# A change to a kernel

A Trainium2 kernel in raw Bass. Each change is traced through the code before it is run; then its result is given, and at the end why.

## The inputs

From the reference program:

~~~python
kernel_name = 'mk_gnn_ffn_d1_gnn_r8_21ac81'
~~~

The reference program's inputs, by name, type and shape:

~~~text
x: float32 [6250, 256]
src: int32 [206250]
dst: int32 [206250]
L0_gnn_W1: float32 [256, 256]
L0_gnn_b1: float32 [256]
L0_gnn_W2: float32 [256, 256]
L0_gnn_b2: float32 [256]
L0_ffn_Wr: float32 [256, 8]
L0_ffn_br: float32 [8]
L0_ffn_ln_g: float32 [8, 256]
L0_ffn_ln_b: float32 [8, 256]
L0_ffn_W1: float32 [8, 256, 1024]
L0_ffn_b1: float32 [8, 1024]
L0_ffn_W2: float32 [8, 1024, 256]
L0_ffn_b2: float32 [8, 256]
~~~

## The kernel

This version passes the check below. Parts that the changes do not touch are left out, as marked.

~~~python
import math
from contextlib import ExitStack
import concourse.bass as bass
from concourse import mybir
P = 128
D = 256
KF = D // P
NODES = 6250
BLOCKS = -(-NODES // P)
PAD_NODES = BLOCKS * P
ROWS = PAD_NODES + P
EDGES = 206250
EDGE_TILES = -(-EDGES // P)
# ... lines 14 to 24 left out
ALL_TILES = (2 * PAD_NODES + EXPERTS * (P - 1)) // P
# ... lines 26 to 62 left out
STEP = 2
BANK_ITEMS = 5
SPAN = BANK_ITEMS * STEP
BANKS_ALL = NODES // SPAN
COLS = -(-BANKS_ALL // P)
# ... lines 68 to 80 left out
TAKEN = BLOCKS - DENSE
# ... lines 82 to 92 left out
LAST = [(P * (b + 1) - 1) // SPAN for b in range(DENSE)]
FIRST_AT, FIRST_PARTS = 14, 6
assert FIRST_AT > LAST[0] + 1 and FIRST_AT + FIRST_PARTS < LAST[1] + BANKS
LAG_SUM, SUM_PARTS = 2, 10
LAG_COMBINE, LAG_HIGH, LAG_LOW = 12, 15, 28
X_EACH, X_RING = BLOCKS // X_LOADS, 2
XW_FIRST, XW_EACH = 17, 4
XW_LAST = XW_FIRST + (COLS - 1) * XW_EACH
LATE = BLOCKS - XW_LAST
LOW_LATER = 2
COL_BLOCKS = P * SPAN // P
PARTS = 5
ROW = D + EXPERTS
W_COLS = KF * HIDDEN
# ... lines 107 to 121 left out
assert EARLY % EARLY_TURN == 0 and EARLY_PAIRS % M == 0 and P * (2 * EARLY - 2 * EXPERTS) + 2 * EXPERTS >= PAIR * EARLY_PAIRS
assert (2 * (PAD_NODES - P * EARLY_PAIRS) + EXPERTS * (P - 1)) // P <= 2 * LATE_PAIRS + SINGLES <= LATE_TILES
assert SINGLES >= EXPERTS and 2 * M < SINGLES + 1 and SINGLES <= 2 * M + 1
POOL_HOLDS = 3 * M + 5
assert NODES % SPAN == 0 and BLOCKS % X_LOADS == 0 and P % STEP == 0 and COLS + 2 <= X_LOADS
assert KF * HIDDEN == HB * D and TOP_ENDS[-1] == BLOCKS and VALUES * LATE_TILES <= BANK
assert W_EVERY * (2 * EXPERTS - 1) + 1 < BLOCKS
assert GROUPS * GRP == EDGE_TILES and HTURNS * HRING == GROUPS and TURNS * U == BLOCKS
assert R % LANES == 0 and G < BANKS and ITEMS <= ADJ_ITEMS and ADJ_ITEMS <= ITEM_COLS * P and PAIR_TURNS * M == PAIRS
# ... lines 131 to 135 left out
class Kernel:
# ... lines 137 to 139 left out
    def sb(self, name, shape, dt):
        return self.ctx.enter_context(self.nc.sbuf_tensor(name, shape, dt))
    def dr(self, name, shape, dt):
        return self.nc.dram_tensor(name, shape, dt, kind="Internal").ap()
def local(nc, st, tag=""):
    def banks(name, shape, dt):
        n = -(-shape[1] // BANK) * BANK
        return st.enter_context(nc.psum_tensor(name + tag, [P, n], dt))[0:shape[0], 0:shape[1]]
    sems = []
    def sem(name):
        sems.append(nc.alloc_semaphore(name + tag))
        return sems[-1]
# ... lines 152 to 155 left out
    return lambda name, shape, dt: st.enter_context(nc.sbuf_tensor(name + tag, shape, dt)), banks, sem
# ... lines 157 to 197 left out
    k.take_lane = k.sb("take_lane", [P, len(TAKES), 2], bf16)
    k.ident_h = k.sb("ident_h", [P, P], fp16)
    k.rows_d = [k.dr(f"rows_d{n}", [PAD_NODES, 2 * D], fp16) for n in range(2)]
    k.rows1_out = k.nc.alloc_semaphore("rows1_out")
    k.adj_in = [k.nc.alloc_semaphore(f"adj_in{q}") for q in range(ADJ_RING)]
    k.oh_at = (k.top - SLOTS_R * (P + CELLS2) * 2) // 64 * 64
    k.ring_at = (k.top - ADJ_RING * ADJ_HALF * P * 2) // 64 * 64
    k.adj_ring = nc.alloc_sbuf_tensor_at("adj_ring", [P, ADJ_RING, ADJ_HALF * P], fp16, offset=k.ring_at)
    k.adj = k.dr("adj", [BLOCKS, P, BLOCKS * P], fp16)
def rows_at(n):
# ... lines 208 to 215 stand in the diff
DONE[0] = FIRST_AT + FIRST_PARTS - 1
ENDED = sorted(range(BLOCKS), key=lambda b: (DONE[b], b < DENSE))
PLACE = {b: i for i, b in enumerate(ENDED)}
def load_adj(k, eng, m):
    b, a = m // 2, m % 2 * ADJ_HALF
    n = min(ADJ_HALF, BLOCKS - a)
    eng.dma_start(k.adj_ring[:, m % ADJ_RING, 0:n * P], k.adj[b][:, a * P:(a + n) * P]).then_inc(k.adj_in[m % ADJ_RING], 16)
class Order:
    def __init__(self, taken):
        self.dense = DENSE if taken else BLOCKS
# ... lines 226 to 229 left out
        for g in range(BLOCKS - self.dense):
            end = PARTS * (1 + (g + 1) * (self.dense - 3) // TAKEN) + 1
            items = [i for i, (t, j) in enumerate(TAKES) if t == g]
            for i in items:
                self.takes[i] = begin + (i - items[0]) * (end + 1 - begin) // len(items)
            begin, done[self.dense + g] = end + 1, self.takes[items[-1]]
        self.blocks = sorted(done, key=lambda b: done[b])
        self.place = {b: i for i, b in enumerate(self.blocks)}
# ... lines 238 to 240 left out
        self.end = self.product[-1] + 9
def places(slots, slot):
    return [i for i, s in enumerate(slots) if s == slot]
# ... lines 244 to 259 left out
    if eng.engine not in k.fits_flag:
# ... lines 261 to 269 left out
def build_layer_one(k, gst):
# ... lines 271 to 273 left out
    k.rows = [own("rows0", [P, BLOCKS, 2 * D], fp16), nc.alloc_sbuf_tensor_at("rows1", [P, BLOCKS, 2 * D], fp16, offset=k.top)]
    xs = k.rows[1][:].bitcast(fp32)
    with ExitStack() as st:
        sb, pb, sem = local(nc, st)
        pool_of = k.rows[0][:].bitcast(i32).rearrange("p b d -> p (b d)")
# ... lines 279 to 308 left out
        first = sb("m_first", [P, COLS, BANK_ITEMS], fp32)
# ... lines 310 to 326 left out
        scale_in = sb("m_scale_in", [P, BLOCKS], fp32)
# ... lines 328 to 345 left out
        assert x_odd_at + X_EACH * D * 4 <= k.oh_at + 2 * (SLOTS_R * (P + CELLS2) - ALL_ITEMS)
# ... lines 347 to 356 left out
        assert nc.sbuf_base <= k.oh_at, nc.sbuf_base - k.oh_at
        ps = st.enter_context(nc.psum_tensor("mp", [P, BANKS * BANK], fp32))
        ps_o = [pb(f"mp_o{q}", [P, 2 * D], fp32) for q in range(2)]
        ps_x = [pb(f"mp_x{q}", [P, 2 * D], fp32) for q in range(2)]
        io_done, ones_done, signed_ready, below_ready, le_ready = (sem("m_" + x) for x in ("io", "ones", "signed", "below", "le_n"))
        (ids, step, heads_in, w_in, b_in, signs, tiles_ready, fine, first_ready, lanes_ready, codes_ready, t_done,
         t_copied, deg_ready, turn_ready, deg_t_done, rooted, dinv_ready, long_ready, long_done, fits_ready,
         var_ready, std_done, norm_ready, hi_done, lo_done) = (sem("m_" + x) for x in (
             "ids", "step", "heads_in", "w_in", "b_in", "signs", "tiles", "fine", "first", "lanes", "codes", "t_done",
             "t_copied", "deg", "turn", "deg_t", "rooted", "dinv", "long", "long_done", "fits", "var", "std",
             "norm", "hi", "lo"))
        (cells_ready, lane_ready, cell_ready, bank_done, emptied, looped, summed, half, agg_ready, act_ready,
# ... lines 369 to 376 stand in the diff
        chunk_in = [sem(f"m_chunk{c}") for c in range(COLS)]
        got = [sem(f"m_got{c}") for c in range(COLS)]
        stored = [sem(f"m_stored{q}") for q in range(2)]
        block = st.enter_context(nc.Block())
        ps_n = ps[:, 0:COLS * SPAN]
        ps_l = ps[0:1, BANK:BANK + 1]
        ps_starts = ps[:, 3 * BANK:3 * BANK + TAKEN]
        def bank(n):
            return ps[:, (n % BANKS) * BANK:(n % BANKS + 1) * BANK]
        def slot(n):
            return n % RING_BANKS * BANK_ITEMS
        def ps_late(b):
            return (ps_x[0], ps_x[1], ps_o[1])[(b - XW_LAST) % 3][:, 0:D]
        def dst_blocks(n):
            return sorted({n * SPAN // P, (n * SPAN + SPAN - 1) // P})
        def turned(b):
            g, o = b // X_EACH, b % X_EACH * P
            return xs[:, g * X_EACH:(g + 1) * X_EACH, :].rearrange("p b d -> p (b d)").rearrange(
                "p (c n) -> p c n", c=KF)[:, :, o:o + P]
        def halves(ap):
            return ap.rearrange("p (c n) -> p c n", c=KF)
# ... lines 398 to 407 left out
        def _(sp):
# ... lines 409 to 436 left out
            sp.wait_ge(got[3], 16 * BANK_ITEMS)
            load_x(6)
            sp.wait_ge(got[4], 16 * BANK_ITEMS)
            load_turned(5)
            load_turned(6)
            sp.dma_start(brow[:], k.io["L0_gnn_b1"][None, :].to_broadcast([P, D])).then_inc(b_in, 16)
            for g in range(X_LOADS):
                sp.wait_ge(xt_in[g], 16)
            sp.wait_ge(b_in, 16)
            def together():
# ... lines 447 to 457 stand in the diff
                made = sum(len(rows_at(n)) for n in range(LAST[0] + 1))
                groups = sorted(range(X_LOADS), key=last_row)
                for g in groups:
                    if last_row(g) < made:
                        store_rows(g)
                store_adj(0)
                for g in groups:
                    if last_row(g) >= made:
                        store_rows(g)
                for n in range(STEPS):
# ... lines 468 to 476 left out
                    for b in at_lag(n, LAG_LOW):
                        sp.wait_ge(lo2_done, PLACE[b] + 1)
                        sp.dma_start(k.rows_d[1][b * P:(b + 1) * P, :], k.rows[1][:, b, :]).then_inc(k.rows1_out, 16)
                for q in range(2):
                    sp.wait_ge(stored[q], 16 * ((DENSE + 1 - q) // 2))
                sp.wait_ge(rows0_out, 16 * X_LOADS)
# ... lines 483 to 485 left out
        def _(pool):
# ... lines 487 to 510 left out
            for g in range(TAKEN):
                start = bass.IndirectOffsetOnAxis(ap=take_i[:, g:g + 1], axis=0)
                pool.indirect_dma_start(out=taken[:, g].rearrange("p j k -> p (j k)"), out_offset=None, in_=k.io["edges"],
                                        in_offset=start).then_inc(taken_in, 16)
            pool.wait_ge(taken_in, 16 * TAKEN)
            def loop(b):
                pool.wait_ge(emptied, LAST[b] + 1)
                nc.gpsimd.tensor_tensor(counts[:, b % 2, b, :], counts[:, b % 2, b, :], k.self_loop[:], ALU.add).then_inc(looped, 1)
            def take(i):
                r = i % TAKE_RING
                if i >= TAKE_RING:
# ... lines 522 to 528 stand in the diff
                    for b in range(DENSE):
                        if LAST[b] + 1 == n:
                            loop(b)
                    if n == TAKE_FROM - 12:
                        pool.wait_ge(norm_ready, BLOCKS)
                        pool.wait_ge(rows0_out, 16 * X_LOADS)
                        pool.wait_ge(take_ready, 2)
                    while i is not None and n >= (TAKE_FROM - 12 if i < TAKE_RING else TAKE_AT[i - TAKE_RING]):
                        take(i)
                        i = next(takes, None)
# ... lines 539 to 541 left out
        def _(dve):
# ... lines 543 to 582 left out
            for n, most in enumerate((TAKE_MOST, TAKE_LAST)):
# ... lines 584 to 603 left out
            def table(c):
                dve.wait_ge(got[c], 16 * BANK_ITEMS)
                shape = [P, BANK_ITEMS, P]
                nc.vector.tensor_tensor(code[:, c], rows_d[:, c, :, 0:P], bc(aim[:, c, :, None], shape), ALU.subtract)
# ... lines 608 to 613 left out
            def begin():
                dve.wait_ge(starts_sum, 1)
                link(nc.vector.tensor_copy(starts[:, 0:TAKEN], ps_starts))
                for n, gs in enumerate((slice(0, TAKEN - 1), slice(TAKEN - 1, TAKEN))):
                    nc.vector.tensor_scalar(take_i[:, gs], starts[:, gs], take_at[:, n:n + 1], None, ALU.add).then_inc(starts_ready, 1)
                over = long[:, COLS * BANK_ITEMS:]
                link(nc.vector.tensor_tensor(over, starts[:, 1:], starts[:, 0:TAKEN], ALU.subtract))
# ... lines 621 to 660 left out
            link(nc.vector.tensor_tensor(deg[:, :, :, 1], counted[:, :, :, 1], deg[:, :, :, 0], ALU.subtract))
# ... lines 662 to 666 left out
            def lows(rows):
                for r in rows:
                    dve.wait_ge(hi_done, ROW_PLACE[r] + 1)
                    src = turned(r) if r < XW_LAST else halves(ps_late(r))
                    nc.vector.scalar_tensor_tensor(halves(k.rows[0][:, r, D:2 * D]), src, scale_in[:, r:r + 1],
                                                   halves(k.rows[0][:, r, 0:D]), ALU.mult, ALU.subtract).then_inc(lo_done, 1)
# ... lines 673 to 686 left out
            def low_half(b):
                i = PLACE[b]
                dve.wait_ge(hi2_done, i + 1)
                nc.vector.tensor_tensor(k.rows[1][:, b, D:2 * D], act_in[:, i % 3, :], k.rows[1][:, b, 0:D],
                                        ALU.subtract).then_inc(lo2_done, 1)
            def takes():
                nc.vector.tensor_copy(k.take_src[:], taken.rearrange("p g j k -> p (g j) k")[:, 0:len(TAKES), 0]).then_inc(take_ready, 1)
                for g in range(TAKEN):
                    n = TAKE_MOST if g < TAKEN - 1 else TAKE_LAST
                    a = g * TAKE_MOST
                    coded = nc.vector.tensor_tensor(k.take_lane[:, a:a + n, :], bc(taken[:, g, 0:n, 1:2], [P, n, 2]),
                                                    bc(take_base[:, g:g + 1, None], [P, n, 2]), ALU.subtract)
                coded.then_inc(take_ready, 1)
            def take_one_hots(h, a, m):
                if h >= TAKE_HOTS:
                    dve.wait_ge(take_used, (h - TAKE_HOTS + 1) * TAKE_GROUP)
                else:
                    dve.wait_ge(take_ready, 2)
                o = h % TAKE_HOTS * TAKE_GROUP
                pairs = [P, m, P // 2, 2]
                nc.vector.tensor_tensor(take_oh[:, o:o + m].rearrange("p r (v t) -> p r v t", t=2),
                                        bc(k.lane_b[:].rearrange("p (v t) -> p v t", t=2)[:, None, :, :], pairs),
                                        bc(k.take_lane[:, a:a + m, :][:, :, None, :], pairs), ALU.is_equal).then_inc(take_hot, 1)
            def together():
                dve.wait_ge(b_in, 16)
                for n in range(STEPS):
# ... lines 713 to 727 left out
                    if n == 0:
# ... lines 729 to 732 left out
                        nc.vector.scalar_tensor_tensor(scale_in[:], inv[:], SCALE, rstd[:], ALU.mult, ALU.mult).then_inc(dinv_ready, 1)
                        nc.vector.tensor_scalar(k.dinv_in[:], inv[:], SCALE, None, ALU.mult).then_inc(dinv_ready, 1)
                        nc.vector.tensor_scalar(k.dinv_out[:, 0:DENSE], inv[:, 0:DENSE], 1.0 / (SCALE * COUNT_SCALE), None, ALU.mult)
                        nc.vector.tensor_scalar(k.dinv_out[:, DENSE:], inv[:, DENSE:], 1.0 / SCALE, None, ALU.mult).then_inc(dinv_ready, 1)
                    if n == 1:
                        dve.wait_ge(dinv_ready, 3)
                    if n == 4:
                        dve.wait_ge(taken_in, 16 * TAKEN)
                        takes()
                    lows(rows_at(n - LOW_LATER))
# ... lines 743 to 752 left out
        def _(pe):
            def turn(c):
# ... lines 755 to 757 left out
                for f, (j0, j1) in enumerate(FOLDS):
# ... lines 759 to 771 left out
            def count_below(c):
                pe.wait_ge(signed_ready, c + 1)
                pe.wait_ge(below_ready, c + 1)
                for t, src in enumerate((signed, below)):
# ... lines 776 to 780 left out
            def weigh(*blocks):
                for b in blocks:
                    pe.wait_ge(xt_in[b // X_EACH], 16)
                    if b >= 2:
                        pe.wait_ge(xw_ready, b - 1)
                    for c in range(KF):
                        mm = nc.tensor.matmul(ps_o[b % 2][:, 0:D], turned(b)[:, c, :], w[:, c, :], start=c == 0, stop=c == KF - 1)
# ... lines 788 to 797 left out
            for c in range(1, COLS):
                turn(c)
                count_below(c - 1)
                if c == 4:
                    pe.wait_ge(valued, TAKEN)
# ... lines 803 to 807 left out
            pe.wait_ge(xw_ready, XW_LAST)
# ... lines 809 to 812 left out
            def weigh_late(b):
                pe.wait_ge(xt_in[b // X_EACH], 16)
                if b >= XW_LAST + 3:
                    pe.wait_ge(lo_done, ROW_PLACE[b - 3] + 1)
                for c in range(KF):
                    mm = nc.tensor.matmul(ps_late(b), turned(b)[:, c, :], w[:, c, :], start=c == 0, stop=c == KF - 1)
                mm.then_inc(xw_done, 1)
            def sum_part(b, part, parts):
                q = b % 2
                order = [s for s in ROW_ORDER if s != b] + [b]
                if part == 0:
                    if b >= 2:
# ... lines 825 to 831 stand in the diff
                        pe.wait_ge(looped, b + 1)
                    mm = nc.tensor.matmul(ps_o[q], counts[:, q, s, :], k.rows[0][:, s, :], start=i == 0, stop=i == BLOCKS - 1)
                if part == parts - 1:
                    mm.then_inc(summed, 1)
            def take(i):
                g, j = TAKES[i]
                b, r, h = DENSE + g, i % TAKE_RING, i // TAKE_GROUP
                if j == 0 and g >= 2:
                    pe.wait_ge(agg_ready, PLACE[b - 2] + 1)
                if i % TAKE_GROUP == 0:
                    pe.wait_ge(take_hot, h + 1)
                pe.wait_ge(took_in[r], 16 * (i // TAKE_RING + 1))
                nc.tensor.matmul(ps_sum(b), take_oh[:, h % TAKE_HOTS * TAKE_GROUP + i % TAKE_GROUP, :], took[:, r, :], start=j == 0,
                                 stop=False).then_inc(take_used, 1)
                if i + 1 == len(TAKES) or TAKES[i + 1][0] > g:
                    nc.tensor.matmul(ps_sum(b), k.ident_h[:], k.rows[0][:, b, :], start=False, stop=True).then_inc(summed, 1)
            def together():
                pe.wait_ge(t_copied, copies(COLS - 1))
                for n in range(max(DONE) + 1):
# ... lines 851 to 860 left out
                    if n < LATE:
                        weigh_late(XW_LAST + n)
                    if FIRST_AT <= n < FIRST_AT + FIRST_PARTS:
                        sum_part(0, n - FIRST_AT, FIRST_PARTS)
                    for i, at in enumerate(TAKE_AT):
                        if at == n:
                            take(i)
                    for b in range(1, DENSE):
                        part = n - LAST[b] - LAG_SUM
                        if 0 <= part < SUM_PARTS:
                            sum_part(b, part, SUM_PARTS)
# ... lines 872 to 874 left out
        def _(act):
# ... lines 876 to 893 left out
            def keep(*blocks):
                for b in blocks:
                    act.wait_ge(xw_done, b + 1)
                    nc.scalar.activation(turned(b), halves(ps_o[b % 2][:, 0:D]), ACT.Copy).then_inc(xw_ready, 1)
# ... lines 898 to 906 left out
            for c in range(COLS):
                beside = list(xw_between(c + 1)) if c + 1 < COLS else []
                if c == 4:
                    act.wait_ge(io_done, 8)
                    act.wait_ge(first_ready, COLS)
                    for g in range(TAKEN):
                        a, o = divmod((DENSE + g) * P, P * SPAN)
                        part, j = o // SPAN, o % SPAN // STEP
                        nc.scalar.activation(start_val[:, g:g + 1], first[:, a, j:j + 1], ACT.Copy,
                                             scale=k.ident[:, part:part + 1]).then_inc(valued, 1)
                for f, (j0, j1) in enumerate(FOLDS):
# ... lines 918 to 936 left out
            def empty(n):
# ... lines 938 to 940 left out
                for b in dst_blocks(n):
# ... lines 942 to 945 left out
                    lo, hi = max(b * P, first_dst), min((b + 1) * P, first_dst + SPAN)
                    last = nc.scalar.activation(
                        counts[:, q, :, lo - b * P:hi - b * P].rearrange("p h (a d) -> p h a d", d=STEP),
                        items[:, :, (lo - first_dst) // STEP:(hi - first_dst) // STEP, :], ACT.Copy, scale=COUNT_SCALE)
                last.then_inc(emptied, 1)
            def together():
                for n in range(STEPS):
                    if n < BANKS_D:
                        empty(n)
                    if n == 1:
                        act.wait_ge(dinv_ready, 1)
                    for r in rows_at(n):
                        if r >= XW_LAST:
                            act.wait_ge(xw_done, r + 1)
                        if r == XW_LAST + 8:
                            act.wait_ge(take_ready, 2)
                        nc.scalar.activation(halves(k.rows[0][:, r, 0:D]), turned(r) if r < XW_LAST else halves(ps_late(r)), ACT.Copy,
                                             scale=scale_in[:, r:r + 1]).then_inc(hi_done, 1)
                    for b in at_lag(n, LAG_HIGH):
                        act.wait_ge(act_ready, PLACE[b] + 1)
                        nc.scalar.activation(k.rows[1][:, b, 0:D], act_in[:, PLACE[b] % 3, :], ACT.Copy).then_inc(hi2_done, 1)
            act.wait_ge(fits_ready, 1)
            choose(k, nc.scalar, together)
def build_general_tables(k, gst):
# ... lines 970 to 977 left out
    with ExitStack() as st:
        sb, pb, sem = local(nc, st)
        spare = k.rows[0][:].bitcast(i32).rearrange("p b d -> p (b d)")
        dst = spare[:, 0:EDGE_TILES]
        part = spare[:, 1 * EDGE_TILES:1 * EDGE_TILES + EDGE_TILES]
        hi = sb("t_hi", [P, EDGE_TILES], bf16)
        lo = sb("t_lo", [P, EDGE_TILES], bf16)
# ... lines 985 to 995 left out
        first = sb("t_first", [BLOCK_WINS, BLOCKS], fp32)
# ... lines 997 to 1018 left out
        (dst_in, lo_done, hi_done, groups_done, step, consts, deg_ready, tot_done, root_done, first_ready, first_out,
         all_in, tile_ready, win_ready, win_t_done, win_t_ready, row_out, row_in, lane_ready, cell_ready,
         t_done, t_copied, minus_ready, diff_ready) = (sem("t_" + x) for x in (
             "dst_in", "lo", "hi", "groups", "step", "consts", "deg", "tot", "root", "first", "first_out", "all_in",
             "tile", "win", "win_t", "win_tr", "row_out", "row_in", "lane", "cell", "t_done", "t_copied", "minus", "diff"))
        diff_used = sem("t_diff_used")
        got = [sem(f"t_got{i}") for i in range(4)]
# ... lines 1026 to 1042 left out
        def _(dve):
            def apart():
# ... lines 1045 to 1050 left out
                link(nc.vector.tensor_single_scalar(part[:], dst[:], 7, ALU.arith_shift_right))
                link(nc.vector.tensor_copy(hi[:], part[:]))
                link(nc.vector.tensor_single_scalar(part[:], dst[:], P - 1, ALU.bitwise_and))
                nc.vector.tensor_scalar(minus_lo[:], part[:], -1.0, None, ALU.mult).then_inc(minus_ready, 1)
                link(nc.vector.tensor_copy(lo[:], part[:]))
                def one_hots(n):
                    for r in range(HRING):
                        if not (isinstance(n, int) and n == 0):
                            dve.wait_ge(groups_done, n * HRING + (r + 1 - HRING))
                        nc.vector.tensor_tensor(
                            oh_lo[:, r, DIFFS:], bc(k.lane_b[:, None, :], [P, GRP - DIFFS, P]),
                            bc(lo[:, bass.ds(n * (HRING * GRP) + (r * GRP + DIFFS), GRP - DIFFS)][:, :, None],
                               [P, GRP - DIFFS, P]), ALU.is_equal).then_inc(lo_done, 1)
                        nc.vector.tensor_tensor(
                            oh_hi[:, r], bc(k.lane_b[:, None, 0:BLOCKS], [P, GRP, BLOCKS]),
                            bc(hi[:, bass.ds(n * (HRING * GRP) + r * GRP, GRP)][:, :, None], [P, GRP, BLOCKS]),
# ... lines 1067 to 1084 left out
                link(nc.vector.tensor_tensor(cum[:], cum[:], tot[:], ALU.subtract))
# ... lines 1086 to 1100 left out
                link(nc.vector.tensor_tensor(tile_f[:], k.item_id[:], win[:], ALU.subtract))
# ... lines 1102 to 1106 left out
                for c in range(ITEM_COLS):
# ... lines 1108 to 1115 left out
                    link(nc.vector.tensor_scalar(rows_c[:, s], rows_d[:, s], win8[:, c:c + 1], -1.0, ALU.subtract, ALU.max))
# ... lines 1117 to 1128 left out
                for base, places, waits in PLAN_PARTS:
                    n = len(places)
                    nc.vector.tensor_copy(plan[:, :, base:base + n], items(bank_row)[:, :, places[0]:places[0] + n])
                    for g, r in enumerate(waits):
# ... lines 1133 to 1157 left out
        def _(pool):
            def apart():
# ... lines 1160 to 1165 left out
                for c in range(ITEM_COLS):
                    if c >= 4:
                        pool.wait_ge(cell_ready, c - 3)
                    for rows, name in ((rows_s, "src"), (rows_d, "dst")):
                        pool.indirect_dma_start(
                            out=rows[:, c % 4, :], out_offset=None, in_=k.io[name].rearrange("(t e) -> t e", e=P),
# ... lines 1172 to 1174 left out
        def _(pe):
            def apart():
                def group(n, first=False, last=False):
                    for r in range(HRING):
                        pe.wait_ge(lo_done, n * HRING + r + 1)
# ... lines 1180 to 1196 left out
                for c in range(ITEM_COLS):
                    for j, rows, ready in ((0, rows_l, lane_ready), (1, rows_c, cell_ready)):
# ... lines 1199 to 1201 left out
                        nc.tensor.transpose(ps_t[(2 * c + j) % 4][:], rows[:, c % 4, :], k.ident[:]).then_inc(t_done, 1)
            apart()
def build_general_rows(k):
    nc = k.nc
    xs = k.rows[1][:].bitcast(fp32)
    with ExitStack() as st:
        sb, pb, sem = local(nc, st)
# ... lines 1209 to 1211 left out
        x_in, step, var_ready, root = (sem("g_" + x) for x in ("x_in", "step", "var", "root"))
# ... lines 1213 to 1219 left out
        def _(dve):
# ... lines 1221 to 1225 left out
            def apart():
# ... lines 1227 to 1232 left out
                for b in range(BLOCKS):
                    hi, lo = k.rows[0][:, b, 0:D], k.rows[0][:, b, D:2 * D]
                    link(nc.vector.tensor_scalar(xs[:, b, :], xs[:, b, :], mv[:, b, 0:1], rstd[:, b:b + 1], ALU.subtract, ALU.mult))
                    link(nc.vector.tensor_scalar(xs[:, b, :], xs[:, b, :], k.dinv_in[:, b:b + 1], None, ALU.mult))
                    link(nc.vector.tensor_copy(hi, xs[:, b, :]))
                    link(nc.vector.tensor_tensor(lo, xs[:, b, :], hi, ALU.subtract))
# ... lines 1239 to 1245 left out
def build_general_adjacency(k):
    nc = k.nc
    with ExitStack() as st:
        sb, pb, sem = local(nc, st)
# ... lines 1250 to 1256 left out
        (iota_done, cells_ready, lane_ready, cell_ready, item_done, emptied, zeroed, block_ready, zeros_set, looped, held) = (
            sem("j_" + x) for x in ("iota", "cells", "lane", "cell", "item", "emptied", "zeroed", "block", "zeros", "looped", "held"))
        stored = [sem(f"j_stored{q}") for q in range(2)]
# ... lines 1260 to 1300 left out
        def _(pe):
            regs = [nc.tensor.alloc_register(f"j_plan{m}") for m in range(max(len(b) + len(w) for _, b, w in PLAN_PARTS))]
            def items(i, q, uses, first):
                for base, places, waits in PLAN_PARTS:
# ... lines 1305 to 1308 left out
                    for j, r in enumerate(places):
# ... lines 1310 to 1355 left out
def build_general_layer(k):
    nc = k.nc
    with ExitStack() as st:
        sb_, pb_, sem_ = local(nc, st)
        sb, pb = (lambda name, shape, dt: sb_("s" + name, shape, dt)), (lambda name, shape, dt: pb_("s" + name, shape, dt))
        sem = lambda name: sem_("s" + name)
# ... lines 1362 to 1370 left out
        w_in, summed, half, agg_ready, agg_t_done, agg_copied, h_done, pre_ready, act_ready, hi_done, lo_done = (
            sem("_" + s) for s in ("w_in", "summed", "half", "agg", "agg_t", "agg_copied", "h", "pre", "act", "hi", "lo"))
        adj_in = [sem(f"_adj_in{q}") for q in range(2)]
        block = st.enter_context(nc.Block())
        WEIGHTS = 32
        rows = k.rows[0]
# ... lines 1377 to 1388 left out
        def _(pe):
            def sum_part(b, part):
                q = b % 2
                if part == 0:
# ... lines 1393 to 1395 left out
                for s in range(part * BLOCKS // PARTS, (part + 1) * BLOCKS // PARTS):
                    mm = nc.tensor.matmul(ps_o[q], adj[:, q, s * P:(s + 1) * P], rows[:, s, :], start=s == 0,
                                          stop=s == BLOCKS - 1)
                if part == PARTS - 1:
# ... lines 1400 to 1414 left out
            def body():
                pe.wait_ge(w_in, WEIGHTS)
                for b in range(BLOCKS + 1):
                    for part in range(PARTS):
                        if b < BLOCKS:
                            sum_part(b, part)
                        if part == 1 and 1 <= b <= BLOCKS:
                            turn_over(b - 1)
                        if part == 2 and 1 <= b <= BLOCKS:
# ... lines 1424 to 1426 left out
        def _(act):
# ... lines 1428 to 1432 left out
            def body():
                for b in range(BLOCKS):
# ... lines 1435 to 1437 left out
                    nc.scalar.activation(k.rows[1][:, b, 0:D], pre[:, q, :], ACT.Copy).then_inc(hi_done, 1)
            body()
        @block.vector
        def _(dve):
# ... lines 1442 to 1451 left out
            def body():
                dve.wait_ge(w_in, WEIGHTS)
                for b in range(BLOCKS):
# ... lines 1455 to 1462 left out
                    nc.vector.tensor_tensor(k.rows[1][:, b, D:2 * D], pre[:, q, :], k.rows[1][:, b, 0:D],
                                            ALU.subtract).then_inc(lo_done, 1)
# ... lines 1465 to 1467 left out
def layer_two(k, order, shared):
# ... lines 1469 to 1471 left out
    sem = lambda name: sem_("r" + name)
    raw = sb("_raw", [P, W_COLS], fp32)
    parts = sb("_parts", [P, 2, W_COLS], fp16)
# ... lines 1475 to 1481 left out
    assert nc.sbuf_base == k.first_at + HB * PAIR * 4
# ... lines 1483 to 1505 left out
    gb_rows, b1_rows = (k.w[0:n, 0, 0, h, 0:2 * P].bitcast(fp32) for h, n in enumerate((2 * EXPERTS * KF, EXPERTS * HB)))
# ... lines 1507 to 1515 left out
    assert nc.sbuf_base <= k.ring_at, nc.sbuf_base - k.ring_at
    def early(name, shape, dt):
# ... lines 1518 to 1520 left out
        assert early_at[0] <= early_end
# ... lines 1522 to 1551 left out
    (w_in, summed, half, agg_ready, agg_t_done, agg_copied, h_done, pre_ready, x2_ready, step,
     var_ready, root, xn_ready, logit, zero_set, zero_out) = (
        sem("_" + s) for s in ("w_in", "summed", "half", "agg", "agg_t", "agg_copied", "h", "pre", "x2",
                                "step", "var", "root", "xn", "logit", "zero_set",
                                "zero_out"))
    wr_in, eps_set = sem("_wr_in"), sem("_eps_set")
    raw_in, w_hi, w_lo, w_out, small_in, small_t, top, gap_ready, exp_done, gates_ready, gates_out = (
        sem("_" + s) for s in ("raw_in", "w_hi", "w_lo", "w_out", "small_in", "small_t", "top", "gap", "exp", "gates",
                                "gates_out"))
    base_set, both_ready, routed, pre_done, lanes_ready, hot_ready, tiles_ready, turn_done, listed = (
        sem("o_" + x) for x in ("base", "both", "s", "pre", "lanes", "hot", "tiles", "turn", "listed"))
    adj_in = k.adj_in
    took_in = [sem(f"_took_in{r}") for r in range(TAKE_RING)]
    half_used, take_hot, take_used = (sem("_" + s) for s in ("half_used", "take_hot", "take_used"))
    x_in = [sem(f"_x_in{q}") for q in range(2)]
    x2_out, xn_out = ([sem(f"_{n}_out{q}") for q in range(2)] for n in ("x2", "xn"))
    up_back, down_back, b2_in, row_free, late_gates = (
        sem("_" + n) for n in ("up_back", "down_back", "b2_in", "row_free", "late_gates"))
# ... lines 1570 to 1572 left out
    two.take_used, two.logit, two.pre_ready, two.both_ready = take_used, logit, pre_ready, both_ready
# ... lines 1574 to 1578 left out
    rows = k.rows[1]
    free_after = [-(-(k.back_at + (i + 1) * 2 * W_COLS * 2 - k.top) // (2 * D * 2)) - 1 for i in range(2 * (EXPERTS - HELD - 1))]
    assert ADJ_HALF - 1 not in free_after and free_after[-1] < BLOCKS - 1 and k.back_at >= k.ring_at + 2 * ADJ_HALF * P * 2
    assert (2 * order.blocks[-1]) % ADJ_RING == 0
# ... lines 1583 to 1585 left out
    def rank(o, n):
        return sum(last_of(o, m) < last_of(o, n) for m in range(len(TOP_ENDS)))
# ... lines 1588 to 1595 left out
    def halves(i):
        if i >= OUT:
            return k.w[:, expert_of(i), i % 2, 0, :], k.w[:, expert_of(i), i % 2, 1, :]
        return parts[:, 0, :], parts[:, 1, :]
    def run_pool(pool):
# ... lines 1601 to 1609 left out
        def weights(i):
            pool.wait_ge(w_lo, i + 1)
            if i < OUT:
                at = i % 2 * 2 * W_COLS
                pool.dma_start(k.w_parts[expert_of(i) - HELD][:, at:at + 2 * W_COLS],
                               parts[:].rearrange("p h n -> p (h n)")).then_inc(w_out, 16)
# ... lines 1616 to 1623 left out
        def take(i):
# ... lines 1625 to 1628 left out
            if i >= TAKE_RING:
                pool.wait_ge(take_used, i - TAKE_RING + 1)
# ... lines 1631 to 1643 left out
        def program(o):
            for slot in range(o.end):
                if slot == list_at(o) - 8:
                    list_constants()
                for i in o.takes:
                    if slot == (0 if i < TAKE_RING else o.takes[i - TAKE_RING] + 1):
                        take(i)
# ... lines 1651 to 1712 left out
    def run_pe(pe):
# ... lines 1714 to 1728 left out
        def take(o, i):
# ... lines 1730 to 1733 left out
            if i % TAKE_GROUP == 0:
                pe.wait_ge(take_hot, h + 1)
            pe.wait_ge(took_in[r], 16 * (i // TAKE_RING + 1))
            nc.tensor.matmul(ps_sum(o, b), take_oh[:, h % 2 * TAKE_GROUP + i % TAKE_GROUP, :], took[:, r, :], start=j == 0,
                             stop=False).then_inc(take_used, 1)
            if i + 1 == len(TAKES) or TAKES[i + 1][0] > g:
                nc.tensor.matmul(ps_sum(o, b), k.ident_h[:], rows[:, b, :], start=False, stop=True).then_inc(summed, 1)
# ... lines 1741 to 1779 left out
        def program(o):
            for slot in range(o.done[-1] + 1):
                b, part = divmod(slot, PARTS)
# ... lines 1783 to 1800 left out
    def run_act(act):
# ... lines 1802 to 1806 left out
        def high_weights(i):
# ... lines 1808 to 1812 left out
            nc.scalar.activation(halves(i)[0], raw[:], ACT.Copy, scale=SCALE).then_inc(w_hi, 1)
# ... lines 1814 to 1817 left out
        def list_values(n):
            act.wait_ge(hot_ready, n + 1)
            for u in range(EARLY_TURN):
                b, hot = n * EARLY_TURN + u, oh_tile[:, n % LIST_RING, 2 * u:2 * u + 2, :]
                valued = nc.scalar.activation(hot, hot, ACT.Copy, scale=k.value[:, b:b + 1])
            valued.then_inc(tiles_ready, 1)
# ... lines 1824 to 1852 left out
    def run_dve(dve):
# ... lines 1854 to 1868 left out
        def take_one_hots(h, a, m):
            if h >= 2:
                dve.wait_ge(take_used, (h - 1) * TAKE_GROUP)
            t = h % 2 * TAKE_GROUP
            pairs = [P, m, P // 2, 2]
            nc.vector.tensor_tensor(take_oh[:, t:t + m].rearrange("p r (v t) -> p r v t", t=2),
                                    bc(k.lane_b[:].rearrange("p (v t) -> p v t", t=2)[:, None, :, :], pairs),
                                    bc(k.take_lane[:, a:a + m, :][:, :, None, :], pairs), ALU.is_equal).then_inc(take_hot, 1)
# ... lines 1877 to 1898 left out
        def low_weights(i):
            hi, lo = halves(i)
            dve.wait_ge(w_hi, i + 1)
            nc.vector.scalar_tensor_tensor(lo, raw[:], SCALE, hi, ALU.mult, ALU.subtract).then_inc(w_lo, 1)
# ... lines 1903 to 1921 left out
        def second_choice(o, n):
# ... lines 1923 to 1925 left out
            nc.vector.tensor_tensor(gap[:, 0:m], best[:, 1, 0:m], best[:, 0, 0:m], ALU.subtract).then_inc(gap_ready, 1)
# ... lines 1927 to 2085 left out
    two.pool, two.sp, two.pe, two.act, two.dve = run_pool, run_sp, run_pe, run_act, run_dve
# ... lines 2087 to 2091 left out
def experts_part(k, o, two, shared):
# ... lines 2093 to 2095 left out
    PER_BANK = HB // HBANKS
    YR = 4
    sb, pb, sem = shared
# ... lines 2099 to 2165 left out
    got = [sem(f"f_got{i}") for i in range(2 * M)]
    staged, to_staged, x_t, x_aff, gated, x_hi, x_lo, up, act_done, h_hi, h_lo, down, y_done, y_ready, added = (
        sem("f_" + x) for x in ("staged", "to", "x_t", "x_aff", "gated", "x_hi", "x_lo", "up", "act", "h_hi", "h_lo", "down",
                                "y_done", "y_ready", "added"))
    base_set, summed, tot_copied, routed, lanes_ready, hot_ready, tiles_ready, turn_done, units_listed, listed = (
        sem("l_" + x) for x in ("base", "summed", "tot", "s", "lanes", "hot", "tiles", "turn", "units", "listed"))
# ... lines 2172 to 2203 left out
    def run_pool(pool):
# ... lines 2205 to 2207 left out
        def gathers(m, rows=k.xn_rows):
# ... lines 2209 to 2261 left out
        if o.takes:
            pool.wait_ge(two.take_used, len(TAKES))
# ... lines 2264 to 2289 left out
        end = ALL_TILES - 1
        pool.wait_ge(got[0], 16 * (PAIR_TURNS + 1))
        pool.wait_ge(x_t, end - 2 * M + 1)
        pool.wait_ge(gated, end - 2 * M + 1)
        hold_waits(k, nc.gpsimd, 0)
        nc.gpsimd.tensor_copy(stage[:, 0:1], k.slot_token[:, end:end + 1]).then_inc(staged, 1)
# ... lines 2296 to 2440 left out
    def run_act(act):
# ... lines 2442 to 2454 left out
        def list_work(u):
            for t in late_turns(u - 1):
                act.wait_ge(hot_ready, t + 1)
                for v, b in enumerate(blocks_of(t)):
                    hot = oh_tile[:, t % LIST_RING, 2 * v:2 * v + 2, :]
                    valued = nc.scalar.activation(hot, hot, ACT.Copy, scale=k.value[:, b:b + 1])
                valued.then_inc(tiles_ready, 1)
# ... lines 2462 to 2518 left out
    def run_dve(dve):
        regs = registers(k, nc.vector, "f_dve", M + 2)
        def split(n, m, ex, begun):
            q = m % 2
            for s in range(2):
                i = (2 * m + s) % (2 * M)
                part = slice(s * P, (s + 1) * P)
# ... lines 2526 to 2532 left out
                nc.vector.tensor_copy(xt[:, q, 0, :, part], src).then_inc(x_hi, 1)
                dve.wait_ge(x_hi, done(n, m, s))
                nc.vector.tensor_tensor(xt[:, q, 1, :, part], src, xt[:, q, 0, :, part], ALU.subtract).then_inc(x_lo, 1)
# ... lines 2536 to 2661 left out
        def turn(n, first, last, early):
# ... lines 2663 to 2666 left out
            for m in range(M):
# ... lines 2668 to 2678 left out
                for b in range(HBANKS):
                    part = slice(b * PER_BANK, (b + 1) * PER_BANK)
                    dve.wait_ge(act_done, bank_done(n, m, b))
                    nc.vector.tensor_copy(hh[:, q, 0, part], h32[:, part]).then_inc(h_hi, 1)
                    dve.wait_ge(h_hi, bank_done(n, m, b))
                    nc.vector.tensor_tensor(hh[:, q, 1, part], h32[:, part], hh[:, q, 0, part],
                                            ALU.subtract).then_inc(h_lo, 1)
# ... lines 2686 to 2694 left out
        def split_single(i, ex):
# ... lines 2696 to 2703 left out
            nc.vector.tensor_tensor(xt[:, u % 2, 1, :, 0:P], src, xt[:, u % 2, 0, :, 0:P], ALU.subtract).then_inc(x_lo, 1)
        def halves_single(i):
            u = PAIRS + i
            dve.wait_ge(down, tiles_through(u - 2))
            for b in range(HBANKS):
                part = slice(b * PER_BANK, (b + 1) * PER_BANK)
                dve.wait_ge(act_done, unit_banks(u, b))
                nc.vector.tensor_copy(hh[:, u % 2, 0, part, 0:P], h32[:, part, 0:P]).then_inc(h_hi, 1)
                dve.wait_ge(h_hi, unit_banks(u, b))
                nc.vector.tensor_tensor(hh[:, u % 2, 1, part, 0:P], h32[:, part, 0:P], hh[:, u % 2, 0, part, 0:P],
                                        ALU.subtract).then_inc(h_lo, 1)
# ... lines 2715 to 2740 left out
def build(nc, io):
    with ExitStack() as ctx:
# ... lines 2743 to 2754 left out
        with nc.Else():
            with ExitStack() as gst:
                k.rows[0] = gst.enter_context(nc.sbuf_tensor("rows0_general", [P, BLOCKS, 2 * D], fp16))
# ... lines 2758 to 2764 left out
def build_rest(k, o):
    nc = k.nc
    k.tag = "" if o.takes else "_general"
    with ExitStack() as kst:
        kst.enter_context(nc.sbuf_tensor("w_held" + k.tag, [P, HELD, 4 * W_COLS], fp16))
# ... lines 2770 to 2825 left out
~~~

## The check

Each version is built for the chip and then run in the instruction-level simulator with its race detector on. The run must end, and the outputs must be finite and agree with the reference within bounds. A version can fail by a data race, a semaphore race, a deadlock, NaN or inf, wrong values, a read of memory that it has not written, or a refusal by the build. The simulator fills memory that was never written with NaN and refuses most reads of bytes that still belong to an earlier tile. The race detector takes semaphore waits and drains, with what follows from them, as order. Queue order serves between TensorE's matmuls and transposes, except in the row-tile case below; on another engine it does not order a compute instruction's write after an earlier compute instruction's read, whatever the distance. It also counts as data races, when nothing orders them, two engines on one PSUM bank and 32-partition quadrant, reads included; two matmuls from different row tiles of one tiling mode into one bank and quadrant; and two Pool instructions in which different Q7 cores both read or both write the same 16 partitions, the cores being counted from each operand's start partition. A wait on an engine's compute instruction covers its earlier compute instructions. Most reads of SBUF or PSUM bytes last written under another tensor's name are refused, padding included.

## Change 1, to the kernel above

~~~diff
--- before.py
+++ after.py
@@ -208,8 +208,11 @@
     if n < 1 or n > LATE:
         return []
     first, end = ((n + i) * XW_LAST // LATE for i in (-1, 0))
-    return [*range(first, end), XW_LAST + n - 1]
-ROW_ORDER = [r for n in range(BLOCKS) for r in rows_at(n)]
+    return [r for r in range(first, end) if r not in POOL_ROWS] + [XW_LAST + n - 1]
+POOL_ROWS = [(3 * i + 1) * XW_LAST // (2 * LATE) for i in range(7)]
+assert len(set(POOL_ROWS)) == 7 and 0 not in POOL_ROWS and POOL_ROWS[-1] < XW_LAST
+MAIN_ROWS = BLOCKS - len(POOL_ROWS)
+ROW_ORDER = [r for n in range(BLOCKS) for r in rows_at(n)] + POOL_ROWS
 ROW_PLACE = {r: i for i, r in enumerate(ROW_ORDER)}
 DONE = ([a + LAG_SUM + SUM_PARTS - 1 for a in LAST]
         + [max(n for n, (g, j) in zip(TAKE_AT, TAKES) if g == t) for t in range(TAKEN)])
@@ -369,8 +372,8 @@
          hi2_done, lo2_done, w_summed, w_ready, xw_done, xw_ready) = (sem("m_" + x) for x in (
              "cells", "lane_oh", "cell_oh", "bank", "emptied", "looped", "summed", "half", "agg", "act", "hi2", "lo2",
              "w_summed", "w_ready", "xw", "xw_ready"))
-        valued, starts_sum, starts_ready, taken_in, take_ready, take_hot, take_used, rows0_out = (sem("m_" + x) for x in (
-            "valued", "starts_sum", "starts", "taken_in", "take", "take_hot", "take_used", "rows0_out"))
+        valued, starts_sum, starts_ready, taken_in, take_ready, take_hot, take_used, rows0_out, pool_hi, pool_lo = (sem("m_" + x) for x in (
+            "valued", "starts_sum", "starts", "taken_in", "take", "take_hot", "take_used", "rows0_out", "pool_hi", "pool_lo"))
         took_in = [sem(f"m_took{r}") for r in range(TAKE_RING)]
         xt_in = [sem(f"m_xt_in{g}") for g in range(X_LOADS)]
         x_in = [sem(f"m_x_in{g}") for g in range(X_LOADS)]
@@ -447,11 +450,12 @@
                 def store_rows(g):
                     n = BLOCKS // X_LOADS
                     sp.wait_ge(lo_done, last_row(g) + 1)
+                    sp.wait_ge(pool_lo, sum(r < (g + 1) * n for r in POOL_ROWS))
                     sp.dma_start(k.rows_d[0][g * n * P:(g + 1) * n * P, :].rearrange("(b p) d -> p b d", p=P),
                                  k.rows[0][:, g * n:(g + 1) * n, :]).then_inc(rows0_out, 16)
                 def last_row(g):
                     n = BLOCKS // X_LOADS
-                    return max(ROW_PLACE[r] for r in range(g * n, (g + 1) * n))
+                    return max(ROW_PLACE[r] for r in range(g * n, (g + 1) * n) if r not in POOL_ROWS)
                 def store_adj(b):
                     sp.wait_ge(looped, b + 1)
                     sp.dma_start(k.adj[b], counts[:, b % 2].rearrange("p h d -> p (h d)")).then_inc(stored[b % 2], 16)
@@ -522,7 +526,17 @@
                     pool.wait_ge(take_used, i - TAKE_RING + 1)
                 pool.indirect_dma_start(out=took[:, r, :], out_offset=None, in_=k.rows_d[0],
                                         in_offset=bass.IndirectOffsetOnAxis(ap=k.take_src[:, i:i + 1], axis=0)).then_inc(took_in[r], 16)
+            def scaled_rows():
+                pool.wait_ge(dinv_ready, 1)
+                pool.wait_ge(xw_ready, XW_LAST)
+                for i, r in enumerate(POOL_ROWS):
+                    hi, lo = halves(k.rows[0][:, r, 0:D]), halves(k.rows[0][:, r, D:2 * D])
+                    nc.gpsimd.tensor_scalar(hi, turned(r), scale_in[:, r:r + 1], None, ALU.mult)
+                    nc.gpsimd.tensor_scalar(turned(r), turned(r), scale_in[:, r:r + 1], None, ALU.mult).then_inc(pool_hi, 1)
+                    pool.wait_ge(pool_hi, i + 1)
+                    nc.gpsimd.tensor_tensor(lo, turned(r), hi, ALU.subtract).then_inc(pool_lo, 1)
             def together():
+                scaled_rows()
                 takes = iter(range(len(TAKES)))
                 i = next(takes)
                 for n in range(STEPS):
@@ -825,7 +839,10 @@
                         pe.wait_ge(agg_ready, PLACE[b - 2] + 1)
                     pe.wait_ge(emptied, LAST[b] + 1)
                 if b == 0:
-                    pe.wait_ge(lo_done, ROW_PLACE[order[(part + 1) * BLOCKS // parts - 1]] + 1 if part < parts - 1 else BLOCKS)
+                    through = ROW_PLACE[order[(part + 1) * BLOCKS // parts - 1]] + 1 if part < parts - 1 else BLOCKS
+                    pe.wait_ge(lo_done, min(through, MAIN_ROWS))
+                    if through > MAIN_ROWS:
+                        pe.wait_ge(pool_lo, through - MAIN_ROWS)
                 for i in range(part * BLOCKS // parts, (part + 1) * BLOCKS // parts):
                     s = order[i]
                     if s == b:
~~~

### Trace

1. The hunks in order.
 - Hunk 1: `rows_at` drops rows in `POOL_ROWS`. `ROW_ORDER` gets them appended, which changes `ROW_PLACE`. `MAIN_ROWS` is new.
 - Hunk 2: two new semaphores, `pool_hi` and `pool_lo`.
 - Hunk 3: `store_rows` also waits on `pool_lo`, and `last_row` skips Pool rows.
 - Hunk 4: Pool gets `scaled_rows()`, called first in its `together`. It touches `k.rows[0][:, r, :]`, `turned(r)` (in `k.rows[1]`) and `scale_in`.
 - Hunk 5: PE's `sum_part` for b = 0 splits its wait between `lo_done` and `pool_lo`.

2. Constants. BLOCKS = ceil(6250/128) = 49. SPAN = 10, BANKS_ALL = 625, COLS = 5. XW_LAST = 17 + 4·4 = 33, LATE = 16. `POOL_ROWS` = (3i+1)·33//32 for i = 0..6: 33//32 = 1, 132//32 = 4, 231//32 = 7, 330//32 = 10, 429//32 = 13, 528//32 = 16, 627//32 = 19. That gives seven distinct rows without 0, all below 33, so the new assert holds. MAIN_ROWS = 42. `POOL_ROWS` is defined after the `def` but before the first printed call of `rows_at`, so the name resolves.

3. Do the counts of `hi_done` and `lo_done` still match? At n = 1 the range is 0..1, so `rows_at(1)` = [0, 33]. At n = 8 it is 14..15, giving [14, 15, 40]. At n = 16 it is 30..32, giving [30, 31, 32, 48]. ACT and DVE both walk `rows_at`, so each increments 42 times in `ROW_PLACE` order 0..41. `lows` waits `hi_done, ROW_PLACE[r] + 1`, at most 42. `weigh_late` waits on `ROW_PLACE[b - 3]` only for b ≥ 36, so b - 3 ≥ 33 is a main row. The counts can all be reached.

4. Hunk 3. X_LOADS must divide 49 and be at least COLS + 2 = 7, and `load_x(6)` fits seven groups. Group 0 (rows 0..6) has Pool rows 1 and 4 and waits for 2. Group 1 (7..13) has 7, 10 and 13 and waits for 5. Group 2 and later wait for 7. Pool produces in ascending order, so each count covers the group's Pool rows. `last_row` never meets an empty group. The stores read complete rows.

5. Hunk 5. For b = 0, `order` is `ROW_ORDER` without 0, then 0. Part 0 ends at order[7], place 8, so through = 9. Part 4 ends at order[39], place 40, so through = 41, which is at most 42, and no Pool row has been used. Part 5 has through = 49, so it waits `lo_done` 42 and `pool_lo` 7, before order[41..47] brings in the Pool rows. Later dense blocks run after this on PE. `takes` go through `rows0_out`, which includes `pool_lo` by step 4. Closed.

6. Can Pool stall for ever? `scaled_rows` waits `dinv_ready` 1, which DVE gives at n == 0, and `xw_ready` 33, which `keep` on ACT gives one per block below 33. PE already waits for `xw_ready, XW_LAST` before its own `together`. Pool's later work at the first `loop(0)` is for n = LAST[0] + 1 = 13, and nothing printed before `dinv_ready` 1 needs it. DVE lines 713 to 727 are left out, but the printed lines show no cycle.

7. Are the new operands legal? Everything `scaled_rows` touches is SBUF: `turned(r)` is fp32 [P, 2, 128], `hi` and `lo` are fp16 [P, 2, 128], and `scale_in[:, r:r + 1]` is fp32 [P, 1]. No PSUM is involved, which matters because GpSimd cannot reach it; rows with `ps_late` are all 33 or above. Steps stay within dim 0 for partitions. `turned(r)` holds xW after `keep`, and `xw_ready` 33 covers that. `scale_in` is covered by `dinv_ready` 1, the increment on the instruction that writes it.

8. Order inside one trip of `scaled_rows`, i = 0, r = 1:
 - A: `nc.gpsimd.tensor_scalar(hi, turned(r), scale_in[:, r:r + 1], None, ALU.mult)` reads `turned(1)` and writes `hi`. It increments nothing.
 - B: `nc.gpsimd.tensor_scalar(turned(r), turned(r), ...).then_inc(pool_hi, 1)` reads and writes `turned(1)`.
 - `pool.wait_ge(pool_hi, i + 1)`, then C reads `turned(1)` and `hi` and writes `lo`.
 Is C ordered behind A and B? The wait on B's increment covers the earlier A, so both reads after a write are ordered.
 Is B's write ordered behind A's read of the same bytes? Between A and B there is no wait, no drain and no semaphore; the only relation is place in the Pool queue. The check states that on an engine other than TensorE queue order does not order a write after an earlier read. The Trainium skill's GPSIMD reference also says completion does not hold back the next Pool instruction. On the chip each Q7 core takes its own 16 partitions in sequence, so the value might survive, but the detector counts waits and drains, and there are none here. The pair A-read, B-write on `turned(1)` is unordered.

9. Does an earlier wait cover it? The waits before A (`dinv_ready`, `xw_ready`) concern DVE and ACT. On trip i = 1 the previous `pool.wait_ge(pool_hi, 1)` precedes A for row 4 and says nothing of that A. The wait for `pool_hi` 2 comes after B was issued. A middle trip (i = 3, r = 10) and the last (i = 6, r = 19) have the same shape, so the unordered pair occurs seven times. By contrast, printed DVE code that rewrites a tile just read, such as `link(nc.vector.tensor_copy(hi[:], part[:]))` before the next write of `part`, puts `link` on the reader.

10. Remaining accesses. `turned(r)` is strided over its group's part of `k.rows[1]`; blocks of one group are disjoint columns, so Pool does not meet `weigh_late`'s reads of blocks 33 and up. Later writes of `k.rows[1][:, b, :]` by `hi2` and `low_half` follow `act_ready`, which follows a sum behind `pool_lo` 7 or `rows0_out`; closed. `k.rows[0]` also serves as scratch through `pool_of`, and Pool now writes rows up to 19 earlier than ACT did. The scratch layout is in lines left out, so that remains open and is not needed.

11. Weighing. Counts, waits, operands and values hold up: hi is the fp16 rounding, and lo is the exact fp32 product minus it. The fault is the in-place scaling of `turned(r)` straight behind a Pool instruction that reads it. It is there on every schedule, from the first Pool row. The forecast is a data race report on `k.rows[1]` bytes between the two `tensor_scalar` instructions.

Verdict before the run: it fails with a data race (chance of passing: 8 in 100).

### Result

The version passed the check. It also gave the right result on a Trainium2 chip.

## Why change 1 passed

A near version was refused by the build:

~~~text
ValueError: I-460: Engine Pool is invalid for TensorScalarPtr instruction. Must be DVE. A scalar_tensor_tensor runs only on the Vector engine (DVE), and the compiler refuses the program. Use nc.vector.scalar_tensor_tensor
  line 553, in _: choose(k, nc.gpsimd, together)
  line 269, in choose: together()
  line 538, in together: scaled_rows()
  line 536, in scaled_rows: nc.gpsimd.scalar_tensor_tensor(lo, turned(r), scale_in[:, r:r + 1], hi, ALU.mult, ALU.subtract).then_inc(pool_lo, 1)
~~~

From that version to this one:

~~~diff
--- before.py
+++ after.py
@@ -210,6 +210,6 @@
     first, end = ((n + i) * XW_LAST // LATE for i in (-1, 0))
     return [r for r in range(first, end) if r not in POOL_ROWS] + [XW_LAST + n - 1]
-POOL_ROWS = [(3 * i + 1) * XW_LAST // (2 * LATE) for i in range(8)]
-assert len(set(POOL_ROWS)) == 8 and 0 not in POOL_ROWS and POOL_ROWS[-1] < XW_LAST
+POOL_ROWS = [(3 * i + 1) * XW_LAST // (2 * LATE) for i in range(7)]
+assert len(set(POOL_ROWS)) == 7 and 0 not in POOL_ROWS and POOL_ROWS[-1] < XW_LAST
 MAIN_ROWS = BLOCKS - len(POOL_ROWS)
 ROW_ORDER = [r for n in range(BLOCKS) for r in rows_at(n)] + POOL_ROWS
@@ -532,7 +532,8 @@
                 for i, r in enumerate(POOL_ROWS):
                     hi, lo = halves(k.rows[0][:, r, 0:D]), halves(k.rows[0][:, r, D:2 * D])
-                    nc.gpsimd.tensor_scalar(hi, turned(r), scale_in[:, r:r + 1], None, ALU.mult).then_inc(pool_hi, 1)
+                    nc.gpsimd.tensor_scalar(hi, turned(r), scale_in[:, r:r + 1], None, ALU.mult)
+                    nc.gpsimd.tensor_scalar(turned(r), turned(r), scale_in[:, r:r + 1], None, ALU.mult).then_inc(pool_hi, 1)
                     pool.wait_ge(pool_hi, i + 1)
-                    nc.gpsimd.scalar_tensor_tensor(lo, turned(r), scale_in[:, r:r + 1], hi, ALU.mult, ALU.subtract).then_inc(pool_lo, 1)
+                    nc.gpsimd.tensor_tensor(lo, turned(r), hi, ALU.subtract).then_inc(pool_lo, 1)
             def together():
                 scaled_rows()
~~~

The riskiest place is the pair of Pool instructions on one tile: `nc.gpsimd.tensor_scalar(hi, turned(r), ...)` reads `turned(r)`, and the next rescales it in place with no wait between. All operands start at partition 0, so core k serves the same 16 partitions in both. The Trainium skill's GPSIMD page says a core starts the next instruction once it has finished its share of the one before. On that page's rule each core has read before it overwrites. The run reported no race, although the check's stated rule for other engines would not count queue order here; the printed result does not explain why.

The later reads are guarded: `pool.wait_ge(pool_hi, i + 1)` covers both instructions before the subtract reads `turned(r)` and `hi`. Nothing else in the printed lines needs the unscaled tile after that, since `rows_at` keeps ACT and DVE off these rows.

The rewrite exists because the near version formed `lo` with `nc.gpsimd.scalar_tensor_tensor`, and I-460 says that runs only on DVE. Storing the fp32 product back into `turned(r)` lets `nc.gpsimd.tensor_tensor(lo, turned(r), hi, ALU.subtract)` do the job. PE consumes the rows behind `pe.wait_ge(pool_lo, through - MAIN_ROWS)`, and the DRAM store behind its own `pool_lo` wait. Going from eight rows to seven is unrelated to the message.

The trace in hindsight. Step 11's forecast, drawn from step 8, went wrong. Step 8 noted that "on the chip each Q7 core takes its own 16 partitions in sequence", then set this aside and held the pair unordered. The forecast took the check's general sentence on queue order to mean a report for these two Pool instructions, the second of which itself reads exactly the `turned(r)` that it overwrites. The printed operands `hi` and `turned(r)` both span all partitions from 0, which shows that the cores match. The check's sentence, read literally, does favour the forecast, and the run disagrees with it.

Step 9's seven repeats and step 11's "on every schedule" rest on the same reading. Step 9's contrast with `link(nc.vector.tensor_copy(hi[:], part[:]))` concerns another kind of pair: there the next write of `part` reads `dst`, not `part`. Steps 2 to 6 recount correctly: seven rows, 42 main increments, and `pool_lo` 7 in part 5. Step 7 checked memory and shapes but never asked whether Pool has each instruction, the question that refused the near version.

To carry over. When work moves to Pool, check that Pool has each instruction (`scalar_tensor_tensor` is DVE only). For a write straight after a Pool read of the same tile, put a wait or an explicit drain between them: the check's stated rule does not count queue order there, even though the run reported nothing for this in-place pair.
